# A change to a kernel

A Trainium2 kernel in raw Bass. Each change is traced through the code before it is run; then its result is given, and at the end why.

## The inputs

From the reference program:

~~~python
kernel_name = 'mk_prb_d1_jaxref_r8_7a434a'
_drawn_inputs = setup_inputs
def setup_inputs(seed: int=0):
    np.random.seed(seed)
    _w = jnp.asarray
    def _L0_attn_setup():
        import jax, jax.numpy as jnp
        import numpy as np
        B, N, D = (8, 128, 512)
        H = 8
        HEAD_DIM = D // H
        E = HEAD_DIM // H
        key = jax.random.key(seed)
        ks = jax.random.split(key, 7)
        s = 0.02
        return {'x': jax.random.normal(ks[0], (B, N, D), dtype=jnp.float32), 'Wqk_w': jax.random.normal(ks[1], (2 * HEAD_DIM, D), dtype=jnp.float32) * s, 'Wqk_b': jnp.zeros((2 * HEAD_DIM,), dtype=jnp.float32), 'Wv_w': jax.random.normal(ks[2], (HEAD_DIM, D), dtype=jnp.float32) * s, 'Wv_b': jnp.zeros((HEAD_DIM,), dtype=jnp.float32), 'Wo_w': jax.random.normal(ks[3], (D, HEAD_DIM), dtype=jnp.float32) * s, 'Wo_b': jnp.zeros((D,), dtype=jnp.float32)}
    _L0_attn_in = _L0_attn_setup()
    def _L0_ffn_setup():
        import jax, jax.numpy as jnp
        import numpy as np
        TOP_K = 2
        key = jax.random.key(seed)
        k0, k1, k2 = jax.random.split(key, 3)
        B, S, D, H, E = (4, 256, 512, 512, 8)
        sc = 1.0 / np.sqrt(D).astype(np.float32)
        x = jax.random.normal(k0, (B, S, D), dtype=jnp.float32)
        W_gate = jax.random.normal(k1, (D, E), dtype=jnp.float32) * sc
        b_gate = jnp.zeros((E,), dtype=jnp.float32)
        W_e = jax.random.normal(k2, (E, D, H), dtype=jnp.float32) * sc
        b_e = jnp.zeros((E, H), dtype=jnp.float32)
        return {'x': x, 'W_gate': W_gate, 'b_gate': b_gate, 'W_e': W_e, 'b_e': b_e}
    _L0_ffn_in = _L0_ffn_setup()
    _d = {'L0_attn_x': _L0_attn_in['x'], 'L0_attn_Wqk_w': _L0_attn_in['Wqk_w'], 'L0_attn_Wqk_b': _L0_attn_in['Wqk_b'], 'L0_attn_Wv_w': _L0_attn_in['Wv_w'], 'L0_attn_Wv_b': _L0_attn_in['Wv_b'], 'L0_attn_Wo_w': _L0_attn_in['Wo_w'], 'L0_attn_Wo_b': _L0_attn_in['Wo_b'], 'L0_ffn_W_gate': _L0_ffn_in['W_gate'], 'L0_ffn_b_gate': _L0_ffn_in['b_gate'], 'L0_ffn_W_e': _L0_ffn_in['W_e'], 'L0_ffn_b_e': _L0_ffn_in['b_e']}
    _x0 = _d['L0_attn_x']
    _d['L0_attn_x'] = jax.random.normal(jax.random.fold_in(jax.random.key(seed), 1), (4, 512, 512), dtype=_x0.dtype)
    del _x0
    return _d
def setup_inputs(seed=0):
    import zlib
    import numpy as np
    out = dict(_drawn_inputs(seed))
    spreads = {'L0_attn_Wqk_b': (0.0, 0.8),
     'L0_attn_Wv_b': (0.0, 0.8),
     'L0_attn_Wo_b': (0.0, 0.1),
     'L0_ffn_b_gate': (0.0, 0.1),
     'L0_ffn_b_e': (0.0, 0.1)}
    factors = {'L0_attn_Wqk_w': 8.0, 'L0_attn_Wv_w': 8.0, 'L0_attn_Wo_w': 8.0}
    for name, (base, spread) in spreads.items():
        noise = np.random.default_rng([zlib.crc32(name.encode()), seed]).standard_normal(out[name].shape)
        drawn = base * np.exp(spread * noise) if base else spread * noise
        out[name] = jnp.asarray(drawn.astype(out[name].dtype))
    for name, factor in factors.items():
        out[name] = (out[name] * factor).astype(out[name].dtype)
    return out
~~~

## The kernel

This version passes the check below. Parts that the changes do not touch are left out, as marked.

~~~python
from contextlib import ExitStack
import concourse.bass as bass
from concourse import mybir
F32 = mybir.dt.float32
F32R = mybir.dt.float32r
BF16 = mybir.dt.bfloat16
I32 = mybir.dt.int32
U32 = mybir.dt.uint32
ALU = mybir.AluOpType
ACT = mybir.ActivationFunctionType
AX = mybir.AxisListType
P = 128
B, N, D = 4, 512, 512
T = B * N
NT = T // P
KC = D // P
H, HE = 8, 8
HD = H * HE
G = 2
HG = H // G
NE, F = 8, 512
PW = 3 * HD + NE
QT = N // P
NS = (2 * T + NE * (P - 1)) // P
NSE = NS + NS % 2
NC = 2 * NT
EPS = 1e-5
VC = HE + 1
RI = 6
RW = 5
RS = 3
LG = 4
K_LAY, Q_LAY = (0, 2, 3, 0), (0, 1, 2, 3)
FREE_0, FREE_1 = NT, 2 * NT
ZERO_AT = FREE_0 + 1
COPY_AT = ZERO_AT, ZERO_AT + 2
SCORES_AT = ZERO_AT + 4
MAX_AT = SCORES_AT + HG * QT // 2 + 1
LAY_AT = FREE_1 + 1
K_AT, Q_AT = LAY_AT + QT - 1, LAY_AT + QT
assert SCORES_AT + H * QT // 2 <= NS and Q_AT < NS - 1
LAG = 2
def attention_and_experts(nc, x, wqk, bqk, wv, bv, wo, bo, wg, bg, we, be, out):
    x_rows = x.rearrange("b n d -> (b n) d")
    out_rows = out.rearrange("b n d -> (b n) d")
    xn_dram = nc.dram_tensor("xn_rows", (T, D), F32).ap()
    y_dram = nc.dram_tensor("expert_rows", (NS * P, F), F32).ap()
    ctx = ExitStack()
    with ctx:
        def sb(name, shape, dt, where=ctx):
            return where.enter_context(nc.sbuf_tensor(name, shape, dt))
        def sem(name):
            return ctx.enter_context(nc.semaphore(name))
        ident = sb("ident", [P, P], F32)
        before = sb("before", [P, P], BF16)
        ones = sb("ones", [P, P], BF16)
        ramp_i = sb("ramp_i", [P, P], I32)
        ramp = sb("ramp", [P, P], F32)
        part_i = sb("part_i", [P, 1], I32)
        part = sb("part", [P, 1], F32)
# ... lines 61 to 67 left out
        gather_i = sb("gather_i", [P, NS], I32)
# ... lines 69 to 71 left out
        top_i = sb("top_i", [P, NT, 8], U32)
        stats = sb("stats", [P, LG, 6], F32)
        mv = sb("mv", [P, NT, 2], F32)
        small = sb("small", [P, 8, NT], F32)
        row_max = sb("row_max", [P, 2, H, QT], F32)
        rows_era = ExitStack()
        row_in = sb("row_in", [P, RI, D], F32, rows_era)
        rows_era.close()
        rout = ExitStack()
        top_f = sb("top_f", [P, NT, 8], F32, rout)
        pick = sb("pick", [P, 2, NT, NE], F32, rout)
        mask = sb("mask", [P, NT + 1, NE], BF16, rout)
        place = sb("place", [P, NT + 1, NE], F32, rout)
        tiles_gt = sb("tiles_gt", [P, NE, NT], F32, rout)
        tri = sb("tri", [P, NE, NE], F32, rout)
        ecol = sb("ecol", [P, 4, NE], F32, rout)
        te_cmp = sb("te_cmp", [P, NS, NE], F32, rout)
        te_f = sb("te_f", [P, NS], F32, rout)
        slot_p = sb("slot_p", [P, 2, NT, NE], F32, rout)
        slot_f = sb("slot_f", [P, 2, NT], F32, rout)
        slot_r = sb("slot_r", [P, 2, 2, NT], I32, rout)
        slot_q = sb("slot_q", [P, 2, NC], F32, rout)
        hot_tile = sb("hot_tile", [P, NC, NSE], F32, rout)
        token_f = sb("token_f", [P, NT], F32, rout)
        rout.close()
        sb("row_in_place", [P, RI, D], F32)
        turned_era = ExitStack()
        t_hi = sb("t_hi", [P, 2, D], F32R, turned_era)
        t_lo = sb("t_lo", [P, 2, D], F32R, turned_era)
        turned_era.close()
        hot_row = sb("hot_row", [P, 3, 4, P], F32R)
        hot_val = sb("hot_val", [P, 3, 4, NSE], F32R)
# ... lines 104 to 111 left out
        lay_0 = sb("lay_0", [P, QT, G * P], F32)
# ... lines 113 to 140 left out
        ps_s = ctx.enter_context(nc.psum_tensor("ps_s", [P, RS, 512], F32))
        ps_t = ctx.enter_context(nc.psum_tensor("ps_t", [P, 2, 512], F32))
        ps_o = ctx.enter_context(nc.psum_tensor("ps_o", [P, 512], F32))
        ps_m = ctx.enter_context(nc.psum_tensor("ps_m", [P, 2, 512], F32))
# ... lines 145 to 147 left out
        pool_step = sem("pool_step")
        dve_step = sem("dve_step")
# ... lines 150 to 168 left out
        experts_known = sem("experts_known")
        hot_ready = sem("hot_ready")
        hot_used = sem("hot_used")
        tokens_found = sem("tokens_found")
        gather_ready = sem("gather_ready")
# ... lines 174 to 183 left out
        k_laid = [sem(f"k_laid{b}") for b in range(B)]
        q_laid = [sem(f"q_laid{b}") for b in range(B)]
# ... lines 186 to 205 left out
        def misc_plan(b, u):
            plan = {0: ([], []),
                    1: ([("o", b - 1, 1)], [("max", 0, 1)] if b == 0 else []),
                    2: ([("k", b + 2, 0)], [("max", b, 1)] if b >= 1 else []),
                    3: ([("turn", b - 1, 0)], [("k", b + 2, 1)]),
                    4: ([("out", b - 1, 0)], [("out", b - 1, 1)]),
                    5: ([("o", b, 0)], [("out", b - 1, 2)]),
                    6: ([("out", b - 1, 3)], [("max", b + 1, 0)]),
                    7: ([("q", b + 2, 0)], [("q", b + 2, 1)])}[u]
            return [[j for j in half if 0 <= j[1] < B] for half in plan]
        FIRST = [("k", 0, 0), ("k", 0, 1), ("q", 0, 0), ("q", 0, 1)]
        def tile_jobs(n):
            return {MAX_AT: [("max", 0, 0)], K_AT: [("k", 1, 0), ("k", 1, 1)], Q_AT: [("q", 1, 0), ("q", 1, 1)]}.get(n, [])
        def tile_scores(n):
            return range(2 * (n - SCORES_AT), 2 * (n - SCORES_AT) + 2) if 0 <= n - SCORES_AT < H * QT // 2 else ()
        LAST = [("o", B - 1, 1), ("turn", B - 1, 0)] + [("out", B - 1, i) for i in range(QT)]
        misc = list(FIRST)
        for n in range(NS):
            misc += tile_jobs(n)
        for b in range(B):
            for u in range(2 * HG):
                for half in misc_plan(b, u):
                    misc += half
        misc += LAST
        misc_no = {job: n for n, job in enumerate(misc)}
        def wait_kept(eng, job):
            m = misc_no[job]
            eng.wait_ge(misc_freed[m % 2], m // 2 + 1)
        def wait_filled(eng, job):
            eng.wait_ge(misc_filled, misc_no[job] + 1)
        def score_bank(n):
            if n < H * QT:
                return (ps_s[:, 2, :], ps_o[:])[n % 2]
            return ps_s[:, n % RS, :]
        def unit_scores(b, u):
            n = 2 * HG * b + u - LAG
            return divmod(n + H, H) if 0 <= n < H * (B - 1) else None
        wp_ps = ps_m[:].rearrange("p a (c n) -> p (a c) n", c=2)[:, :, 0:3 * HD]
        def lay_out(eng, step, steps, b, which, tiles=range(QT)):
            s, first, hi_at, lo_at, laid = ((0, 0.0, (2, 10), 18, q_laid[b]) if which == "q" else
                                            (1, 1.0, (2, 18), 10, k_laid[b]))
            exact = proj[:, QT * b:QT * (b + 1), 0:2 * HD].rearrange("p i (h e s) -> p i h e s", e=HE, s=2)[:, :, :, :, s]
            heads = lay[(Q_LAY if which == "q" else K_LAY)[b]][:].rearrange("p i (h c) -> p i h c", c=32)
            for i in tiles:
                for at in hi_at:
                    eng.tensor_copy(heads[:, i, :, at:at + HE].bitcast(F32R), exact[:, i]).then_inc(step, 1)
                eng.memset(heads[:, i, :, 0:2], first).then_inc(step, 1)
                steps[0] += 3
            eng.wait_ge(step, steps[0])
            for i in tiles:
                eng.tensor_tensor(heads[:, i, :, lo_at:lo_at + HE], exact[:, i], heads[:, i, :, hi_at[0]:hi_at[0] + HE],
                                  ALU.subtract).then_inc(laid, 1)
        block = ctx.enter_context(nc.Block())
        @block.sync
        def _(sp):
            def load_x(i):
                if i >= RI:
                    sp.wait_ge(xn_made, i - RI + 1)
                sp.dma_start(row_in[:, i % RI, :], x_rows[i * P:(i + 1) * P, :]).then_inc(x_in[i % RI], 16)
# ... lines 265 to 273 left out
            def load_w(c):
                if c >= RW:
                    sp.wait_ge(w_lo_made, c - RW + 1)
                e, half = divmod(c, 2)
                src = we[e].rearrange("(c p) h -> p c h", p=P)[:, 2 * half:2 * half + 2, :]
                sp.dma_start(stage[:, c % RW, :, :], src).then_inc(w_in[c % RW], 16)
            for i in range(2, RI):
                load_x(i)
            def row(ap):
                return ap.rearrange("(a d) -> a d", a=1).to_broadcast([P, ap.shape[0]])
# ... lines 284 to 299 left out
            sp.wait_ge(w_hi_made, 2 * NE)
            sp.dma_start(bias_e[:], be.rearrange("(a e) h -> a e h", a=1).to_broadcast([P, NE, F])).then_inc(bias_e_in, 16)
            def load_heads(b, g):
                wait_kept(sp, ("k", b, g))
                if b < 3:
                    sp.wait_ge(heads_zero[b], 2 * (g + 1) - (b == 1))
                    if b == 1:
                        sp.wait_ge(pair_zero, 1)
                else:
                    sp.wait_ge(logits_ready, (b - 2) * 2 * HG * HG)
                for j in range(HG):
                    rows = slice(32 * j, 32 * j + 32)
                    sp.dma_start(k_head[b % 3][rows, g * HG + j, :].bitcast(F32), k_t[b % 2][rows, g, :].bitcast(F32)).then_inc(heads_in[b % 3][g], 16)
# ... lines 313 to 319 left out
            def load_acc(i):
                sp.dma_start(acc[:, i, :], x_rows[i * P:(i + 1) * P, :]).then_inc(acc_in[i], 16)
            def store(i):
                wait_kept(sp, ("out", i // QT, i % QT))
                sp.dma_start(out_rows[i * P:(i + 1) * P, :], res[:, i % 4, :]).then_inc(res_out[i % 4], 16)
            load_heads(1, 1)
            sp.wait_ge(y_made, NS)
            for i in range(QT):
                load_acc(i)
# ... lines 329 to 339 left out
        def _(pool):
            steps = [0]
            def link(ins):
                steps[0] += 1
                ins.then_inc(pool_step, 1)
                pool.wait_ge(pool_step, steps[0])
            link(pool.memset(ident[:], 0.0))
            pool.affine_select(out=ident[:], in_=ident[:], compare_op=ALU.not_equal, fill=1.0, base=0,
# ... lines 348 to 352 left out
            link(pool.iota(ramp_i[:], pattern=[[1, P]], base=0, channel_multiplier=0))
            pool.tensor_copy(ramp[:], ramp_i[:]).then_inc(consts_ready, 1)
            link(pool.iota(part_i[:], pattern=[[0, 1]], base=0, channel_multiplier=1))
            pool.tensor_copy(part[:], part_i[:]).then_inc(consts_ready, 1)
            link(pool.memset(lower[:], 1.0))
            pool.affine_select(out=lower[:], in_=lower[:], compare_op=ALU.is_gt, fill=0.0, base=0,
                               pattern=[[1, NE], [-1, NE]], channel_multiplier=0).then_inc(consts_ready, 1)
            for c in range(2 * NE):
# ... lines 361 to 364 left out
                pool.tensor_tensor(w_split[:, e, 1, cs, :], stage[:, c % RW, :, :], w_split[:, e, 0, cs, :].bitcast(F32),
                                   ALU.subtract).then_inc(w_lo_made, 1)
            pool.wait_ge(w_hi_made, 2 * NE)
            pool.wait_ge(w_lo_made, 2 * NE)
            pool.wait_ge(projected, NT)
            pool.wait_ge(proj_kept, NT)
            link(pool.memset(lay_0[:], 0.0))
            lay_out(pool, pool_step, steps, 0, "k")
            for g in range(G):
                wait_filled(pool, ("k", 0, g))
            lay_out(pool, pool_step, steps, 0, "q")
            for s in range(4):
                pool.wait_ge(xn_out[s], 16 * NT // 4)
            pool.wait_ge(xn_made, NT)
            pool.wait_ge(gather_ready, 1)
            def gather(n):
                if n >= RI:
                    pool.wait_ge(rows_turned, n - RI + 1)
                pool.indirect_dma_start(row_in[:, n % RI, :], None, xn_dram,
                                        bass.IndirectOffsetOnAxis(ap=gather_i[:, n:n + 1], axis=0)).then_inc(rows_in[n % RI], 16)
            for n in range(RI):
                gather(n)
            pool.wait_ge(biases_in, 64)
            pool.tensor_scalar(bias_o[:], bias_o[:], 0.5, None, ALU.mult).then_inc(half_bias, 1)
            pool.wait_ge(half_bias, 1)
            for n in range(NS):
                if n == NS - 1:
                    pool.wait_ge(y_biased, NS)
                    pool.memset(k_head1[:, 2:4, :].bitcast(F32), 0.0).then_inc(heads_zero[1], 1)
                pool.wait_ge(y_relu, n + 1)
                pool.tensor_tensor(row_mid[:, n % 4, :], row_mid[:, n % 4, :], bias_o[:], ALU.add).then_inc(y_done, 1)
                if n + RI < NS:
                    gather(n + RI)
                if n == FREE_1 - 1:
                    pool.wait_ge(y_made, FREE_1)
                    pool.memset(lay_2[:], 0.0).then_inc(lay_zero, 1)
                    pool.memset(lay_1[:], 0.0).then_inc(lay_zero, 1)
            pool.wait_ge(y_made, NS)
            pool.wait_ge(y_biased, NS)
            for hs in (slice(4, 6), slice(6, 8)):
                pool.memset(k_head1[:, hs, :].bitcast(F32), 0.0).then_inc(heads_zero[1], 1)
            for h in range(0, H, 2):
                pool.memset(k_head2[:, h:h + 2, :].bitcast(F32), 0.0).then_inc(heads_zero[2], 1)
            wait_filled(pool, ("max", 0, 1))
            lay_out(pool, pool_step, steps, 3, "k")
            for s in range(4):
                pool.wait_ge(y_out[s], 16 * ((NS - s + 3) // 4))
            def add_rows(i, r, before_it, landed):
                pool.wait_ge(before_it[i], 16)
                pool.indirect_dma_start(acc[:, i, :], None, y_dram,
                                        bass.IndirectOffsetOnAxis(ap=slots_i[:, r, i:i + 1], axis=0),
                                        compute_op=ALU.add).then_inc(landed[i], 16)
            for i in range(NT + 2):
                if i < NT:
# ... lines 419 to 425 left out
        def _(act):
            act.wait_ge(consts_ready, 2)
            def split_w(c):
                e, half = divmod(c, 2)
                act.wait_ge(w_in[c % RW], 16 * (c // RW + 1))
                act.activation(w_split[:, e, 0, 2 * half:2 * half + 2, :], stage[:, c % RW, :, :],
                               ACT.Copy).then_inc(w_hi_made, 1)
            def hi(i):
                act.wait_ge(turned, i + 1)
                if i >= 2:
                    act.wait_ge(projected, i - 1)
                act.activation(t_hi[:, i % 2, :], ps_t[:, i % 2, :], ACT.Copy).then_inc(hi_made, 1)
            def root(g):
                act.wait_ge(var_ready, g + 1)
                act.activation(small[:, 1, LG * g:LG * (g + 1)], small[:, 0, LG * g:LG * (g + 1)], ACT.Sqrt).then_inc(root_ready, 1)
# ... lines 441 to 445 left out
            for i in range(NT):
# ... lines 447 to 450 left out
                if i == 1:
                    act.activation(wo_hi[:], ps_s[:, 2, :], ACT.Copy).then_inc(weights_split, 1)
                if i >= 4:
                    act.wait_ge(turned, i - 3)
# ... lines 455 to 463 left out
            def rows_high(n):
                act.wait_ge(rows_turned, n + 1)
                if n >= 2:
                    act.wait_ge(y_made, n - 1)
                act.activation(t_hi[:, n % 2, :], ps_t[:, n % 2, :], ACT.Copy).then_inc(rows_hi, 1)
            def relu(n):
                act.wait_ge(y_biased, n + 1)
                act.activation(row_mid[:, n % 4, :], row_mid[:, n % 4, :], ACT.Relu, scale=0.5).then_inc(y_relu, 1)
            def keep(kind, b, g):
                m = misc_no[(kind, b, g)]
                act.wait_ge(misc_filled, m + 1)
                if kind == "k":
                    if b >= 2:
                        for part in range(G):
                            act.wait_ge(heads_in[(b - 2) % 3][part], 16 * HG * ((b - 2) // 3 + 1))
                    dst = k_t[b % 2][:, g, :]
                elif kind == "q":
                    if b >= 3:
                        act.wait_ge(logits_ready, HG * 2 * HG * (b - 2))
                    dst = q_t[b % 3][:, g, :]
                elif kind == "max":
                    dst = q_t[b % 3][:, g, :]
                else:
                    if b >= 1:
                        wait_filled(act, ("out", b - 1, QT - 1))
                    dst = o_t[:]
                act.activation(dst, ps_m[:, m % 2, :], ACT.Copy).then_inc(misc_freed[m % 2], 1)
            KEPT = ("k", "q", "max", "turn")
            act.activation(small[:, 7, 0:1], eps_t[:], ACT.Exp).then_inc(exp_table, 1)
            for job in FIRST:
                keep(*job)
            for n in range(NS + 1):
                if n < NS:
                    rows_high(n)
                if n >= 1:
                    relu(n - 1)
                    for job in tile_jobs(n - 1):
                        keep(*job)
            def keep_o(b, g):
                act.wait_ge(pv_done, 2 * HG * b + HG * (g + 1))
                if 2 * b + g >= 2:
                    wait_filled(act, ("o", b - 1, g))
                act.activation(o_sum[:, g, :], ps_o[:], ACT.Copy).then_inc(o_kept, 1)
# ... lines 507 to 529 left out
        def _(dve):
            steps = [0]
            def link(ins):
                steps[0] += 1
                ins.then_inc(dve_step, 1)
                dve.wait_ge(dve_step, steps[0])
            dve.memset(ps_o[:], 0.0).then_inc(dve_step, 1)
            steps[0] += 1
            def moments(g):
                group = range(LG * g, LG * (g + 1))
                for i in group:
                    dve.wait_ge(x_in[i % RI], 16 * (i // RI + 1))
                    dve.bn_stats(stats[:, i % LG, :], row_in[:, i % RI, :]).then_inc(dve_step, 1)
                    steps[0] += 1
                base = steps[0] - LG
                for i in group:
                    dve.wait_ge(dve_step, base + i % LG + 1)
                    dve.bn_aggr(mv[:, i, :], stats[:, i % LG, :]).then_inc(dve_step, 1)
                    steps[0] += 1
# ... lines 549 to 551 left out
            def scales(g):
                ts = slice(LG * g, LG * (g + 1))
                d, r, a, c = (small[:, k, ts] for k in (0, 2, 3, 4))
                dve.wait_ge(var_ready, g + 1)
                dve.wait_ge(root_ready, g + 1)
                link(dve.reciprocal(r, small[:, 1, ts]))
                link(dve.tensor_tensor(a, r, r, ALU.mult))
                link(dve.tensor_tensor(c, a, d, ALU.mult))
                link(dve.tensor_scalar(a, c, -0.5, 1.5, ALU.mult, ALU.add))
                link(dve.tensor_tensor(small[:, 5, ts], r, a, ALU.mult))
                dve.scalar_tensor_tensor(out=small[:, 6, ts], in0=mv[:, ts, 0], scalar=-1.0,
                                         in1=small[:, 5, ts], op0=ALU.mult, op1=ALU.mult).then_inc(norm_ready, 1)
            def low(i):
                dve.wait_ge(hi_made, i + 1)
                if i >= 2:
                    dve.wait_ge(projected, i - 1)
                dve.tensor_tensor(t_lo[:, i % 2, :], ps_t[:, i % 2, :], t_hi[:, i % 2, :].bitcast(F32),
                                  ALU.subtract).then_inc(lo_made, 1)
            def keep_proj(i):
                dve.wait_ge(projected, i + 1)
                if i == 0:
                    dve.wait_ge(biases_in, 64)
                dve.tensor_tensor(proj[:, i, :], ps_s[:, i % 2, 0:PW], bias_p[:], ALU.add).then_inc(proj_kept, 1)
            def top(i):
                dve.wait_ge(proj_kept, i + 1)
                logits = proj[:, i, 3 * HD:PW]
                link(dve.max(top_v[:, i, :], logits))
                dve.max_index(top_i[:, i, :], top_v[:, i, :], logits).then_inc(dve_step, 1)
                steps[0] += 1
            moments(0)
            scales(0)
            dve.wait_ge(weights_turned, 1)
            dve.wait_ge(weights_split, 2)
            dve.tensor_tensor(wp_lo[:, :, 0:3 * HD], wp_ps, wp_hi[:, :, 0:3 * HD].bitcast(F32), ALU.subtract).then_inc(weights_split, 1)
            dve.tensor_tensor(wp_lo[:, :, 3 * HD:PW], gate_w[:], wp_hi[:, :, 3 * HD:PW].bitcast(F32),
                              ALU.subtract).then_inc(weights_split, 1)
            for i in range(NT):
                low(i)
# ... lines 590 to 593 left out
                if i == 1:
                    dve.wait_ge(weights_split, 5)
                    dve.tensor_tensor(wo_lo[:], ps_s[:, 2, :], wo_hi[:].bitcast(F32), ALU.subtract).then_inc(weights_split, 1)
                if i >= 1:
                    keep_proj(i - 1)
                if i >= 1:
                    top(i - 1)
            keep_proj(NT - 1)
            top(NT - 1)
            dve.wait_ge(dve_step, steps[0])
            link(dve.tensor_copy(top_f[:], top_i[:]))
            dve.wait_ge(consts_ready, 6)
            ramp8 = ramp[:, 0:NE].unsqueeze(1).to_broadcast([P, NT, NE])
            for r in range(2):
                ins = dve.tensor_tensor(pick[:, r], ramp8, top_f[:, :, r:r + 1].to_broadcast([P, NT, NE]), ALU.is_equal)
                ins.then_inc(dve_step, 1)
                steps[0] += 1
            dve.memset(mask[:, NT, :], 0.0).then_inc(mask_ready, 1)
            dve.wait_ge(dve_step, steps[0])
            dve.tensor_tensor(mask[:, 0:NT, :], pick[:, 0], pick[:, 1], ALU.add).then_inc(mask_ready, 1)
            link(dve.tensor_scalar(token_f[:], ramp[:, 0:NT], float(P), None, ALU.mult))
            link(dve.tensor_scalar(token_f[:], token_f[:], part[:, 0:1], None, ALU.add))
            dve.wait_ge(counted, 1)
            ps_c = ps_s[:, 0, 0:(NT + 1) * NE].rearrange("p (i e) -> p i e", e=NE)
            thresholds = ramp[:, 0:NT].unsqueeze(1).to_broadcast([P, NE, NT])
            link(dve.scalar_tensor_tensor(out=tiles_gt[:], in0=ps_c[:, NT, :].unsqueeze(2).to_broadcast([P, NE, NT]), scalar=1.0 / P,
                                          in1=thresholds, op0=ALU.mult, op1=ALU.is_gt))
            link(dve.tensor_reduce(ecol[:, 1, :], tiles_gt[:], AX.X, ALU.add))
            link(dve.tensor_tensor(tri[:], lower[:], ecol[:, 1:2, :].to_broadcast([P, NE, NE]), ALU.mult))
            link(dve.tensor_reduce(ecol[:, 2, :], tri[:], AX.X, ALU.add))
            link(dve.tensor_scalar(ecol[:, 0, :], ecol[:, 2, :], float(P), None, ALU.mult))
            link(dve.tensor_tensor(place[:, 0:NT, :], ps_c[:, 0:NT, :], ecol[:, 0:1, :].to_broadcast([P, NT, NE]), ALU.add))
            for r in range(2):
                dve.tensor_tensor(slot_p[:, r], place[:, 0:NT, :], pick[:, r], ALU.mult).then_inc(dve_step, 1)
            steps[0] += 2
            dve.wait_ge(dve_step, steps[0])
            link(dve.tensor_reduce(slot_f[:], slot_p[:], AX.X, ALU.add))
            link(dve.tensor_copy(slots_i[:], slot_f[:]))
            dve.tensor_scalar(slot_r[:, 0], slots_i[:], P - 1, None, ALU.bitwise_and).then_inc(dve_step, 1)
            dve.tensor_scalar(slot_r[:, 1], slots_i[:], P.bit_length() - 1, None, ALU.arith_shift_right).then_inc(dve_step, 1)
            steps[0] += 2
            dve.wait_ge(dve_step, steps[0])
            link(dve.tensor_copy(slot_q[:], slot_r[:].rearrange("p a r i -> p a (r i)")))
            link(dve.tensor_tensor(hot_tile[:], ramp[:, 0:NSE].unsqueeze(1).to_broadcast([P, NC, NSE]),
                                   slot_q[:, 1, :].unsqueeze(2).to_broadcast([P, NC, NSE]), ALU.is_equal))
            for c in range(0, NC, 4):
                at, i = (c // 4) % 3, c % NT
                if c >= 12:
                    dve.wait_ge(hot_used, c // 4 - 2)
                dve.tensor_tensor(hot_val[:, at], hot_tile[:, c:c + 4, :], token_f[:, i:i + 4].unsqueeze(2).to_broadcast([P, 4, NSE]),
                                  ALU.mult).then_inc(hot_ready, 1)
                dve.tensor_tensor(hot_row[:, at], ramp[:].unsqueeze(1).to_broadcast([P, 4, P]),
                                  slot_q[:, 0, c:c + 4].unsqueeze(2).to_broadcast([P, 4, P]), ALU.is_equal).then_inc(hot_ready, 1)
            link(dve.tensor_tensor(ecol[:, 3, :], ecol[:, 1, :], ecol[:, 2, :], ALU.add))
            link(dve.tensor_tensor(te_cmp[:], ecol[:, 3:4, :].to_broadcast([P, NS, NE]),
                                   ramp[:, 0:NS].unsqueeze(2).to_broadcast([P, NS, NE]), ALU.is_le))
            link(dve.tensor_reduce(te_f[:], te_cmp[:], AX.X, ALU.add))
            dve.tensor_scalar(expert_i[:], te_f[:], float(NE - 1), None, ALU.min).then_inc(experts_known, 1)
            dve.wait_ge(tokens_found, 1)
            dve.tensor_copy(gather_i[:], ps_s[:, 1, 0:NS]).then_inc(gather_ready, 1)
            def rows_low(n):
                dve.wait_ge(rows_hi, n + 1)
                dve.tensor_tensor(t_lo[:, n % 2, :], ps_t[:, n % 2, :], t_hi[:, n % 2, :].bitcast(F32),
                                  ALU.subtract).then_inc(rows_lo, 1)
            dve.wait_ge(experts_known, 1)
            dve.wait_ge(bias_e_in, 16)
            def maximum(b, h, i):
                n = QT * (H * b + h) + i
                dve.wait_ge(scores_ready, n + 1)
                if b >= 2 and h == 0 and i == 0:
                    dve.wait_ge(max_laid, 2 * (b - 1))
                dve.tensor_reduce(row_max[:, b % 2, h, i:i + 1], score_bank(n), AX.X, ALU.max).then_inc(max_done, 1)
            def lay_max(b, g):
                dve.wait_ge(max_done, QT * (H * b + HG * (g + 1)))
                dve.wait_ge(q_laid[b], QT)
                mx = row_max[:, b % 2, HG * g:HG * (g + 1), :].rearrange("p h i -> p i h")
                heads = lay[Q_LAY[b]][:].rearrange("p i (h c) -> p i h c", c=32)[:, :, HG * g:HG * (g + 1), :]
                link(dve.tensor_scalar(heads[:, :, :, 0].bitcast(F32R), mx, -1.0, None, ALU.mult))
                dve.scalar_tensor_tensor(out=heads[:, :, :, 1], in0=mx, scalar=-1.0, in1=heads[:, :, :, 0],
                                         op0=ALU.mult, op1=ALU.subtract).then_inc(max_laid, 1)
            for n in range(NS + 1):
                if n < NS:
                    rows_low(n)
                if n >= 1:
# ... lines 678 to 681 left out
                    dve.tensor_tensor(row_mid[:, (n - 1) % 4, :], ps_s[:, (n - 1) % 2, :], bias_e[:, bass.ds(e, 1), :].rearrange("p a h -> p (a h)"),
                                      ALU.add).then_inc(y_biased, 1)
                    if 0 <= n - ZERO_AT < 4:
                        hs = slice(2 * (n - ZERO_AT), 2 * (n - ZERO_AT) + 2)
                        dve.memset(k_head0[:, hs, :].bitcast(F32), 0.0).then_inc(heads_zero[0], 1)
                    for s in tile_scores(n - 1):
                        maximum(0, s // QT, s % QT)
                    if n == MAX_AT:
                        lay_max(0, 0)
                    if 0 <= n - LAY_AT < QT:
                        dve.wait_ge(lay_zero, 2)
                        for which in ("k", "q"):
                            lay_out(dve, dve_step, steps, 1, which, (n - LAY_AT,))
            dve.wait_ge(y_biased, NS)
            dve.memset(k_head1[:, 0:2, :].bitcast(F32), 0.0).then_inc(pair_zero, 1)
            lay_max(0, 1)
            dve.memset(v_ones[:, :, :, HE:VC], float(HD) ** 0.5).then_inc(v_laid, 1)
            for b in range(B):
                ts = slice(QT * b, QT * (b + 1))
                dve.tensor_copy(v_ones[:, ts, :, 0:HE],
                                proj[:, ts, 2 * HD:3 * HD].rearrange("p i (h e) -> p i h e", e=HE)).then_inc(v_laid, 1)
            link(dve.memset(lay_3[:], 0.0))
            lay_out(dve, dve_step, steps, 2, "k")
            wait_filled(dve, ("k", 1, 1))
            lay_out(dve, dve_step, steps, 2, "q")
            def lay_o(b, g):
# ... lines 708 to 715 left out
                for i in range(QT - 1):
                    dve.tensor_tensor(exact[:, i], sums[:, i, :, 0:HE], o_inv[:, i, :].unsqueeze(2).to_broadcast([P, HG, HE]), ALU.mult).then_inc(dve_step, 1)
                    steps[0] += 1
                i = QT - 1
                dve.tensor_tensor(exact[:, i], sums[:, i, :, 0:HE], o_inv[:, i, :].unsqueeze(2).to_broadcast([P, HG, HE]), ALU.mult).then_inc(misc_freed[m % 2], 1)
                dve.wait_ge(dve_step, steps[0])
                dve.wait_ge(misc_freed[m % 2], m // 2 + 1)
                link(dve.tensor_copy(o_tok[:, :, cs].bitcast(F32R), o_exact[:, :, cs]))
                dve.tensor_tensor(o_tok[:, :, HD + g * HG * HE:HD + (g + 1) * HG * HE], o_exact[:, :, cs],
                                  o_tok[:, :, cs], ALU.subtract).then_inc(o_laid, 1)
            def result(b, i):
                n = QT * b + i
                m = misc_no[("out", b, i)]
                dve.wait_ge(yb_in[n], 16)
                if n >= 4:
                    dve.wait_ge(res_out[n % 4], 16 * (n // 4))
                dve.wait_ge(misc_filled, m + 1)
                dve.tensor_tensor(res[:, n % 4, :], ps_m[:, m % 2, :], acc[:, n, :], ALU.add).then_inc(misc_freed[m % 2], 1)
            def serve(jobs):
                for kind, b, g in jobs:
                    if kind == "o":
                        lay_o(b, g)
                    elif kind == "out":
                        result(b, g)
# ... lines 740 to 752 left out
        def _(pe):
# ... lines 754 to 763 left out
            def turn(i):
                pe.wait_ge(xn_made, i + 1)
                if i >= 2:
                    pe.wait_ge(lo_made, i - 1)
                for c in range(KC):
                    mm = pe.transpose(ps_t[:, i % 2, c * P:(c + 1) * P], row_mid[:, i % 4, c * P:(c + 1) * P], ident[:])
                mm.then_inc(turned, 1)
# ... lines 771 to 789 left out
            def fill(kind, b, g):
                m = misc_no[(kind, b, g)]
                if m >= 2:
                    pe.wait_ge(misc_freed[m % 2], m // 2)
                bank = ps_m[:, m % 2, :]
                if kind in ("k", "q", "max"):
                    if kind == "k":
                        pe.wait_ge(k_laid[b], QT)
                    elif kind == "q":
                        pe.wait_ge(q_laid[b], QT)
                    else:
                        pe.wait_ge(max_laid, 2 * b + g + 1)
                    src = lay[(K_LAY if kind == "k" else Q_LAY)[b]]
                    for i in range(QT):
                        mm = pe.transpose(bank[:, i * P:(i + 1) * P], src[:, i, g * P:(g + 1) * P], ident[:])
                elif kind == "o":
                    pe.wait_ge(o_kept, 2 * b + g + 1)
                    for i in range(QT):
                        mm = pe.transpose(bank[:, i * P:(i + 1) * P], o_sum[:, g, i * P:(i + 1) * P], ident[:])
                elif kind == "turn":
                    pe.wait_ge(o_laid, 2 * b + 2)
                    for i in range(QT):
                        mm = pe.transpose(bank[:, i * P:(i + 1) * P], o_tok[:, i, :], ident[:])
                else:
                    wait_kept(pe, ("turn", b, 0))
                    ts = slice(g * P, (g + 1) * P)
                    pe.matmul(bank, o_t[:, ts], wo_hi[:], start=True, stop=False)
                    mm = pe.matmul(bank, o_t[:, ts], wo_lo[:], start=False, stop=True)
                mm.then_inc(misc_filled, 1)
# ... lines 819 to 831 left out
            def logits(b, u, j):
                g, kt = divmod(u, QT)
                n = HG * (2 * HG * b + u) + j
                if n >= 2:
                    pe.wait_ge(exp_done, n - 1)
                if kt == 0 and j == 0:
                    wait_kept(pe, ("max", b, g))
                pe.matmul(ps_t[:, n % 2, :], k_head[b % 3][:, g * HG + j, kt * P:(kt + 1) * P], q_t[b % 3][:, g, :],
                          start=True, stop=True).then_inc(logits_ready, 1)
# ... lines 841 to 855 left out
            pe.matmul(counts[:, :, :], before[:], mask[:, :, :], start=True, stop=False)
            for i in range(NT):
                later = NT - i
                mm = pe.matmul(counts[:, i + 1:NT + 1, :], ones[:], mask[:, i:i + 1, :].to_broadcast([P, later, NE]),
                               start=False, stop=(i == NT - 1))
            mm.then_inc(counted, 1)
            for job in FIRST[:2]:
                fill(*job)
            for c in range(NC):
                if c % 4 == 0:
                    pe.wait_ge(hot_ready, 2 * (c // 4 + 1))
                at = (c // 4) % 3, c % 4
                mm = pe.matmul(ps_s[:, 1, 0:NSE], hot_row[:, at[0], at[1], :], hot_val[:, at[0], at[1], :], start=(c == 0), stop=(c == NC - 1))
                if c % 4 == 3 and c < NC - 1:
                    mm.then_inc(hot_used, 1)
            mm.then_inc(tokens_found, 1)
            for job in FIRST[2:]:
                fill(*job)
            def turn_rows(n):
                pe.wait_ge(rows_in[n % RI], 16 * (n // RI + 1))
                if n >= 2:
                    pe.wait_ge(rows_lo, n - 1)
                for c in range(KC):
                    mm = pe.transpose(ps_t[:, n % 2, c * P:(c + 1) * P], row_in[:, n % RI, c * P:(c + 1) * P], ident[:])
                mm.then_inc(rows_turned, 1)
            pe.wait_ge(experts_known, 1)
            pe.wait_ge(w_hi_made, 2 * NE)
            pe.wait_ge(w_lo_made, 2 * NE)
            turn_rows(0)
            for n in range(NS):
# ... lines 886 to 902 left out
                for job in tile_jobs(n):
                    fill(*job)
            pe.wait_ge(rows_lo, NS)
            for b in range(B):
                for u in range(2 * HG):
# ... lines 908 to 923 left out
_INS = ['L0_attn_x', 'L0_attn_Wqk_w', 'L0_attn_Wqk_b', 'L0_attn_Wv_w', 'L0_attn_Wv_b', 'L0_attn_Wo_w', 'L0_attn_Wo_b',
        'L0_ffn_W_gate', 'L0_ffn_b_gate', 'L0_ffn_W_e', 'L0_ffn_b_e']
_OUTS = [((B, N, D), 'float32')]
def kernel(**inputs):
# ... lines 928 to 933 left out
    for name in _INS:
        a = _np.ascontiguousarray(inputs[name])
        arrays[f"in_{name}_dram"] = a
        args.append(nc.dram_tensor(f"in_{name}_dram", a.shape, _mybir.dt.from_np(a.dtype), kind="ExternalInput").ap())
    for i, (shape, dtype) in enumerate(_OUTS):
        dt = _mybir.dt.from_np(_np.dtype(dtype))
        args.append(nc.dram_tensor(f"out_{i}_dram", shape, dt, kind="ExternalOutput").ap())
# ... lines 941 to 944 left out
~~~

## The check

Each version is built for the chip and then run in the instruction-level simulator with its race detector on. The run must end, and the outputs must be finite and agree with the reference within bounds. A version can fail by a data race, a semaphore race, a deadlock, NaN or inf, wrong values, a read of memory that it has not written, or a refusal by the build. The simulator fills memory that was never written with NaN and refuses most reads of bytes that still belong to an earlier tile.

## Change 1, to the kernel above

~~~diff
--- before.py
+++ after.py
@@ -32,12 +32,13 @@
 LG = 4
 K_LAY, Q_LAY = (0, 2, 3, 0), (0, 1, 2, 3)
 FREE_0, FREE_1 = NT, 2 * NT
+K0_AT, Q0_AT = 6, 10
 ZERO_AT = FREE_0 + 1
 COPY_AT = ZERO_AT, ZERO_AT + 2
 SCORES_AT = ZERO_AT + 4
 MAX_AT = SCORES_AT + HG * QT // 2 + 1
 LAY_AT = FREE_1 + 1
-K_AT, Q_AT = LAY_AT + QT - 1, LAY_AT + QT
+K_AT, Q_AT = LAY_AT + 1, LAY_AT + 2
 assert SCORES_AT + H * QT // 2 <= NS and Q_AT < NS - 1
 LAG = 2
 def attention_and_experts(nc, x, wqk, bqk, wv, bv, wo, bo, wg, bg, we, be, out):
@@ -78,7 +79,8 @@
         row_in = sb("row_in", [P, RI, D], F32, rows_era)
         rows_era.close()
         rout = ExitStack()
-        top_f = sb("top_f", [P, NT, 8], F32, rout)
+        sb("rows_first", [P, 3, D], F32, rout)
+        top_f = sb("top_f", [P, 2, NT], F32, rout)
         pick = sb("pick", [P, 2, NT, NE], F32, rout)
         mask = sb("mask", [P, NT + 1, NE], BF16, rout)
         place = sb("place", [P, NT + 1, NE], F32, rout)
@@ -91,7 +93,6 @@
         slot_f = sb("slot_f", [P, 2, NT], F32, rout)
         slot_r = sb("slot_r", [P, 2, 2, NT], I32, rout)
         slot_q = sb("slot_q", [P, 2, NC], F32, rout)
-        hot_tile = sb("hot_tile", [P, NC, NSE], F32, rout)
         token_f = sb("token_f", [P, NT], F32, rout)
         rout.close()
         sb("row_in_place", [P, RI, D], F32)
@@ -213,13 +214,12 @@
                     6: ([("out", b - 1, 3)], [("max", b + 1, 0)]),
                     7: ([("q", b + 2, 0)], [("q", b + 2, 1)])}[u]
             return [[j for j in half if 0 <= j[1] < B] for half in plan]
-        FIRST = [("k", 0, 0), ("k", 0, 1), ("q", 0, 0), ("q", 0, 1)]
         def tile_jobs(n):
-            return {MAX_AT: [("max", 0, 0)], K_AT: [("k", 1, 0), ("k", 1, 1)], Q_AT: [("q", 1, 0), ("q", 1, 1)]}.get(n, [])
+            return {K0_AT: [("k", 0, 0), ("k", 0, 1)], Q0_AT: [("q", 0, 0), ("q", 0, 1)], MAX_AT: [("max", 0, 0)], K_AT: [("k", 1, 0), ("k", 1, 1)], Q_AT: [("q", 1, 0), ("q", 1, 1)]}.get(n, [])
         def tile_scores(n):
             return range(2 * (n - SCORES_AT), 2 * (n - SCORES_AT) + 2) if 0 <= n - SCORES_AT < H * QT // 2 else ()
         LAST = [("o", B - 1, 1), ("turn", B - 1, 0)] + [("out", B - 1, i) for i in range(QT)]
-        misc = list(FIRST)
+        misc = []
         for n in range(NS):
             misc += tile_jobs(n)
         for b in range(B):
@@ -241,20 +241,18 @@
             n = 2 * HG * b + u - LAG
             return divmod(n + H, H) if 0 <= n < H * (B - 1) else None
         wp_ps = ps_m[:].rearrange("p a (c n) -> p (a c) n", c=2)[:, :, 0:3 * HD]
-        def lay_out(eng, step, steps, b, which, tiles=range(QT)):
+        def lay_out(eng, step, steps, b, which):
             s, first, hi_at, lo_at, laid = ((0, 0.0, (2, 10), 18, q_laid[b]) if which == "q" else
                                             (1, 1.0, (2, 18), 10, k_laid[b]))
             exact = proj[:, QT * b:QT * (b + 1), 0:2 * HD].rearrange("p i (h e s) -> p i h e s", e=HE, s=2)[:, :, :, :, s]
             heads = lay[(Q_LAY if which == "q" else K_LAY)[b]][:].rearrange("p i (h c) -> p i h c", c=32)
-            for i in tiles:
-                for at in hi_at:
-                    eng.tensor_copy(heads[:, i, :, at:at + HE].bitcast(F32R), exact[:, i]).then_inc(step, 1)
-                eng.memset(heads[:, i, :, 0:2], first).then_inc(step, 1)
-                steps[0] += 3
+            for at in hi_at:
+                eng.tensor_copy(heads[:, :, :, at:at + HE].bitcast(F32R), exact).then_inc(step, 1)
+            eng.memset(heads[:, :, :, 0:2], first).then_inc(step, 1)
+            steps[0] += 3
             eng.wait_ge(step, steps[0])
-            for i in tiles:
-                eng.tensor_tensor(heads[:, i, :, lo_at:lo_at + HE], exact[:, i], heads[:, i, :, hi_at[0]:hi_at[0] + HE],
-                                  ALU.subtract).then_inc(laid, 1)
+            eng.tensor_tensor(heads[:, :, :, lo_at:lo_at + HE], exact, heads[:, :, :, hi_at[0]:hi_at[0] + HE],
+                              ALU.subtract).then_inc(laid, 1)
         block = ctx.enter_context(nc.Block())
         @block.sync
         def _(sp):
@@ -368,11 +366,6 @@
             pool.wait_ge(w_lo_made, 2 * NE)
             pool.wait_ge(projected, NT)
             pool.wait_ge(proj_kept, NT)
-            link(pool.memset(lay_0[:], 0.0))
-            lay_out(pool, pool_step, steps, 0, "k")
-            for g in range(G):
-                wait_filled(pool, ("k", 0, g))
-            lay_out(pool, pool_step, steps, 0, "q")
             for s in range(4):
                 pool.wait_ge(xn_out[s], 16 * NT // 4)
             pool.wait_ge(xn_made, NT)
@@ -383,10 +376,13 @@
                 pool.indirect_dma_start(row_in[:, n % RI, :], None, xn_dram,
                                         bass.IndirectOffsetOnAxis(ap=gather_i[:, n:n + 1], axis=0)).then_inc(rows_in[n % RI], 16)
             for n in range(RI):
+                if n == 3:
+                    pool.wait_ge(experts_known, 1)
                 gather(n)
             pool.wait_ge(biases_in, 64)
             pool.tensor_scalar(bias_o[:], bias_o[:], 0.5, None, ALU.mult).then_inc(half_bias, 1)
             pool.wait_ge(half_bias, 1)
+            link(pool.memset(lay_0[:], 0.0))
             for n in range(NS):
                 if n == NS - 1:
                     pool.wait_ge(y_biased, NS)
@@ -395,6 +391,11 @@
                 pool.tensor_tensor(row_mid[:, n % 4, :], row_mid[:, n % 4, :], bias_o[:], ALU.add).then_inc(y_done, 1)
                 if n + RI < NS:
                     gather(n + RI)
+                if n == 1:
+                    lay_out(pool, pool_step, steps, 0, "k")
+                if n == K0_AT + 1:
+                    wait_filled(pool, ("k", 0, 1))
+                    lay_out(pool, pool_step, steps, 0, "q")
                 if n == FREE_1 - 1:
                     pool.wait_ge(y_made, FREE_1)
                     pool.memset(lay_2[:], 0.0).then_inc(lay_zero, 1)
@@ -490,8 +491,6 @@
                 act.activation(dst, ps_m[:, m % 2, :], ACT.Copy).then_inc(misc_freed[m % 2], 1)
             KEPT = ("k", "q", "max", "turn")
             act.activation(small[:, 7, 0:1], eps_t[:], ACT.Exp).then_inc(exp_table, 1)
-            for job in FIRST:
-                keep(*job)
             for n in range(NS + 1):
                 if n < NS:
                     rows_high(n)
@@ -601,18 +600,13 @@
             keep_proj(NT - 1)
             top(NT - 1)
             dve.wait_ge(dve_step, steps[0])
-            link(dve.tensor_copy(top_f[:], top_i[:]))
+            link(dve.tensor_copy(top_f[:], top_i[:, :, 0:2].rearrange("p i r -> p r i")))
             dve.wait_ge(consts_ready, 6)
-            ramp8 = ramp[:, 0:NE].unsqueeze(1).to_broadcast([P, NT, NE])
-            for r in range(2):
-                ins = dve.tensor_tensor(pick[:, r], ramp8, top_f[:, :, r:r + 1].to_broadcast([P, NT, NE]), ALU.is_equal)
-                ins.then_inc(dve_step, 1)
-                steps[0] += 1
+            link(dve.tensor_tensor(pick[:], ramp[:, 0:NE].unsqueeze(1).unsqueeze(1).to_broadcast([P, 2, NT, NE]),
+                                   top_f[:].unsqueeze(3).to_broadcast([P, 2, NT, NE]), ALU.is_equal))
             dve.memset(mask[:, NT, :], 0.0).then_inc(mask_ready, 1)
-            dve.wait_ge(dve_step, steps[0])
             dve.tensor_tensor(mask[:, 0:NT, :], pick[:, 0], pick[:, 1], ALU.add).then_inc(mask_ready, 1)
-            link(dve.tensor_scalar(token_f[:], ramp[:, 0:NT], float(P), None, ALU.mult))
-            link(dve.tensor_scalar(token_f[:], token_f[:], part[:, 0:1], None, ALU.add))
+            link(dve.tensor_scalar(token_f[:], ramp[:, 0:NT], float(P), part[:, 0:1], ALU.mult, ALU.add))
             dve.wait_ge(counted, 1)
             ps_c = ps_s[:, 0, 0:(NT + 1) * NE].rearrange("p (i e) -> p i e", e=NE)
             thresholds = ramp[:, 0:NT].unsqueeze(1).to_broadcast([P, NE, NT])
@@ -623,10 +617,7 @@
             link(dve.tensor_reduce(ecol[:, 2, :], tri[:], AX.X, ALU.add))
             link(dve.tensor_scalar(ecol[:, 0, :], ecol[:, 2, :], float(P), None, ALU.mult))
             link(dve.tensor_tensor(place[:, 0:NT, :], ps_c[:, 0:NT, :], ecol[:, 0:1, :].to_broadcast([P, NT, NE]), ALU.add))
-            for r in range(2):
-                dve.tensor_tensor(slot_p[:, r], place[:, 0:NT, :], pick[:, r], ALU.mult).then_inc(dve_step, 1)
-            steps[0] += 2
-            dve.wait_ge(dve_step, steps[0])
+            link(dve.tensor_tensor(slot_p[:], place[:, 0:NT, :].unsqueeze(1).to_broadcast([P, 2, NT, NE]), pick[:], ALU.mult))
             link(dve.tensor_reduce(slot_f[:], slot_p[:], AX.X, ALU.add))
             link(dve.tensor_copy(slots_i[:], slot_f[:]))
             dve.tensor_scalar(slot_r[:, 0], slots_i[:], P - 1, None, ALU.bitwise_and).then_inc(dve_step, 1)
@@ -634,23 +625,20 @@
             steps[0] += 2
             dve.wait_ge(dve_step, steps[0])
             link(dve.tensor_copy(slot_q[:], slot_r[:].rearrange("p a r i -> p a (r i)")))
-            link(dve.tensor_tensor(hot_tile[:], ramp[:, 0:NSE].unsqueeze(1).to_broadcast([P, NC, NSE]),
-                                   slot_q[:, 1, :].unsqueeze(2).to_broadcast([P, NC, NSE]), ALU.is_equal))
-            for c in range(0, NC, 4):
-                at, i = (c // 4) % 3, c % NT
-                if c >= 12:
+            for c in range(NC):
+                at, i = ((c // 4) % 3, c % 4), c % NT
+                if c >= 12 and c % 4 == 0:
                     dve.wait_ge(hot_used, c // 4 - 2)
-                dve.tensor_tensor(hot_val[:, at], hot_tile[:, c:c + 4, :], token_f[:, i:i + 4].unsqueeze(2).to_broadcast([P, 4, NSE]),
-                                  ALU.mult).then_inc(hot_ready, 1)
-                dve.tensor_tensor(hot_row[:, at], ramp[:].unsqueeze(1).to_broadcast([P, 4, P]),
-                                  slot_q[:, 0, c:c + 4].unsqueeze(2).to_broadcast([P, 4, P]), ALU.is_equal).then_inc(hot_ready, 1)
+                dve.tensor_scalar(hot_val[:, at[0], at[1], :], ramp[:, 0:NSE], slot_q[:, 1, c:c + 1], token_f[:, i:i + 1],
+                                  ALU.is_equal, ALU.mult).then_inc(hot_ready, 1)
+                dve.tensor_scalar(hot_row[:, at[0], at[1], :], ramp[:], slot_q[:, 0, c:c + 1], None, ALU.is_equal).then_inc(hot_ready, 1)
+            dve.wait_ge(tokens_found, 1)
+            dve.tensor_copy(gather_i[:], ps_s[:, 1, 0:NS]).then_inc(gather_ready, 1)
             link(dve.tensor_tensor(ecol[:, 3, :], ecol[:, 1, :], ecol[:, 2, :], ALU.add))
             link(dve.tensor_tensor(te_cmp[:], ecol[:, 3:4, :].to_broadcast([P, NS, NE]),
                                    ramp[:, 0:NS].unsqueeze(2).to_broadcast([P, NS, NE]), ALU.is_le))
             link(dve.tensor_reduce(te_f[:], te_cmp[:], AX.X, ALU.add))
             dve.tensor_scalar(expert_i[:], te_f[:], float(NE - 1), None, ALU.min).then_inc(experts_known, 1)
-            dve.wait_ge(tokens_found, 1)
-            dve.tensor_copy(gather_i[:], ps_s[:, 1, 0:NS]).then_inc(gather_ready, 1)
             def rows_low(n):
                 dve.wait_ge(rows_hi, n + 1)
                 dve.tensor_tensor(t_lo[:, n % 2, :], ps_t[:, n % 2, :], t_hi[:, n % 2, :].bitcast(F32),
@@ -665,7 +653,7 @@
                 dve.tensor_reduce(row_max[:, b % 2, h, i:i + 1], score_bank(n), AX.X, ALU.max).then_inc(max_done, 1)
             def lay_max(b, g):
                 dve.wait_ge(max_done, QT * (H * b + HG * (g + 1)))
-                dve.wait_ge(q_laid[b], QT)
+                dve.wait_ge(q_laid[b], 1)
                 mx = row_max[:, b % 2, HG * g:HG * (g + 1), :].rearrange("p h i -> p i h")
                 heads = lay[Q_LAY[b]][:].rearrange("p i (h c) -> p i h c", c=32)[:, :, HG * g:HG * (g + 1), :]
                 link(dve.tensor_scalar(heads[:, :, :, 0].bitcast(F32R), mx, -1.0, None, ALU.mult))
@@ -688,10 +676,10 @@
                         maximum(0, s // QT, s % QT)
                     if n == MAX_AT:
                         lay_max(0, 0)
-                    if 0 <= n - LAY_AT < QT:
+                    if n == LAY_AT:
                         dve.wait_ge(lay_zero, 2)
                         for which in ("k", "q"):
-                            lay_out(dve, dve_step, steps, 1, which, (n - LAY_AT,))
+                            lay_out(dve, dve_step, steps, 1, which)
             dve.wait_ge(y_biased, NS)
             dve.memset(k_head1[:, 0:2, :].bitcast(F32), 0.0).then_inc(pair_zero, 1)
             lay_max(0, 1)
@@ -794,9 +782,9 @@
                 bank = ps_m[:, m % 2, :]
                 if kind in ("k", "q", "max"):
                     if kind == "k":
-                        pe.wait_ge(k_laid[b], QT)
+                        pe.wait_ge(k_laid[b], 1)
                     elif kind == "q":
-                        pe.wait_ge(q_laid[b], QT)
+                        pe.wait_ge(q_laid[b], 1)
                     else:
                         pe.wait_ge(max_laid, 2 * b + g + 1)
                     src = lay[(K_LAY if kind == "k" else Q_LAY)[b]]
@@ -859,18 +847,13 @@
                 mm = pe.matmul(counts[:, i + 1:NT + 1, :], ones[:], mask[:, i:i + 1, :].to_broadcast([P, later, NE]),
                                start=False, stop=(i == NT - 1))
             mm.then_inc(counted, 1)
-            for job in FIRST[:2]:
-                fill(*job)
             for c in range(NC):
-                if c % 4 == 0:
-                    pe.wait_ge(hot_ready, 2 * (c // 4 + 1))
+                pe.wait_ge(hot_ready, 2 * (c + 1))
                 at = (c // 4) % 3, c % 4
                 mm = pe.matmul(ps_s[:, 1, 0:NSE], hot_row[:, at[0], at[1], :], hot_val[:, at[0], at[1], :], start=(c == 0), stop=(c == NC - 1))
                 if c % 4 == 3 and c < NC - 1:
                     mm.then_inc(hot_used, 1)
             mm.then_inc(tokens_found, 1)
-            for job in FIRST[2:]:
-                fill(*job)
             def turn_rows(n):
                 pe.wait_ge(rows_in[n % RI], 16 * (n // RI + 1))
                 if n >= 2:
~~~

### Trace

1. Hunks in diff order.
   - `K0_AT, Q0_AT = 6, 10` are new; `K_AT, Q_AT` change.
   - `rout` gains `rows_first`, shrinks `top_f`, loses `hot_tile`.
   - `FIRST` goes; its four jobs enter `tile_jobs`.
   - `lay_out` takes all tiles in one instruction, so `k_laid`/`q_laid` rise by 1, not by QT.
   - Pool: the lay_0 memset moves to just before the tile loop and its `lay_out` calls into the loop, and gathers 0-2 precede an `experts_known` wait.
   - ACT and PE lose their FIRST loops.
   - DVE: `top_f`, `pick`, `token_f`, `slot_p` and the hot loop are rewritten; `gather_i` moves ahead of the expert table; batch 1 is laid at one tile.
   - PE: `hot_ready` is waited per column.

2. Constants. NT=16, NS=(4096+1016)//128=39, NSE=40, ZERO_AT=17, SCORES_AT=21, MAX_AT=30, LAY_AT=33, K_AT=34, Q_AT=35. The assert holds: 37<=39 and 35<38. `misc` is k00=0, k01=1, q00=2, q01=3, max00=4, k1=5,6, q1=7,8, the same numbering as with FIRST, so later parities of `misc_freed` and ps_m banks do not move.

3. Does `rout` still fit under the 12288 bytes of `row_in_place`? Bytes: rows_first 6144, top_f 128, pick 1024, mask 272, place 544, tiles_gt 512, tri 256, ecol 128, te_cmp 1248, te_f 156, slot_p 1024, slot_f 128, slot_r 256, slot_q 256, token_f 64. The sum is 12140. Rounding each to 32 gives 12160, to 64 gives 12288. None passes the end, so `hot_row` behind it is not overlapped.

4. Do gathers 0-2 land on live routing data? `row_in[:, 0:3, :]` is bytes 0-6143, exactly `rows_first`, which nobody uses. The first live tensor, `top_f`, starts at 6144, in slot 3. Gathers 3-5 follow `pool.wait_ge(experts_known, 1)`, raised by the `expert_i` instruction, the last reader of `te_f`; `te_cmp` and `ecol` were linked before it. `slot_q` and `token_f` are last read by the hot loop; PE waits `hot_ready` 64, raises `tokens_found`, DVE waits it and raises `gather_ready`, which Pool waits. `mask` is read by the count matmuls, which precede `counted`. Ordered.

5. Now the routing tensors occupy slots 3-5 of the x rows. Can DVE write `top_f` while x rows there are still read? DVE has passed `keep_proj(15)`, hence `projected` 16, which rests on `turn(15)` and its `xn_made` 16. The moments are DVE's own, with semaphore waits. Closed.

6. Hot loop by hand. c=0: at=(0,0); two writes, `hot_ready` 2, and PE waits 2. c=12: at=(0,0) again, DVE waits `hot_used` 1, raised by the matmul of c=3. c=28: slot 7%3=1, last used by c=16..19, needing `hot_used` 5, raised at c=19. c=31: PE waits 64, DVE raises 2*32=64. No DVE wait asks for more than 5 of the 7 increments. Values: `(ramp == slot_q) * token_f[c%16]`, as `hot_tile` times token before; `slot_q` is flattened (r i), so c=16 is r=1, i=0. Both pointer scalars are float32; the Trainium skill requires two [P, 1] scalars to share a dtype. Both are linked before use.

7. Other routing rewrites. `top_f` takes `top_i[:, :, 0:2]` as (r, i), and `pick[:, r, i, e]` compares `top_f[r, i]` with e. `pick` is linked before `mask`. `token_f` is ramp*128+part in one instruction, with `consts_ready` 6 waited above. `slot_p[r]` is place times `pick[r]`. Are three free dims legal for a two-input op? The Trainium skill's DVE scalar-operand page names the layout as three 3-D patterns, and its SBUF page counts partitions apart through `num_active_channels`, so [2, 16, 8] and [4, 8, 8] fit.

8. `gather_i` now precedes `experts_known`. Could PE overwrite ps_s bank 1 first, or wait in a circle? PE raises `tokens_found` before waiting `experts_known`, and DVE needs nothing from Pool in between. The next use of bank 1 is tile 1, which needs `turn_rows(1)`, a gather and therefore `gather_ready`. No circle.

9. lay_out. Each call makes three step increments (two copies, one memset) and adds 3, then one subtraction raising `laid` to 1. The printed waits, in `fill` and `lay_max`, all ask 1. `heads` strides 256, 32, 1 and `exact` strides 200, 16, 2 cover the four tiles as the per-tile form did. The read after write is closed by `eng.wait_ge(step, steps[0])`. Any wait in the unprinted lines cannot be checked.

10. lay_0 on Pool: could it deadlock? Pool memsets and links before the loop, and at n=1 (after `y_relu` 2 and `gather(7)`) lays k. PE reaches tile 6, waits `k_laid[0]` 1, fills m=0 and 1. ACT keeps them at its trip 7, after `relu(6)`. Pool at n=7 needs `y_relu` 8, which comes from PE tile 7, past the fill; then `misc_filled` 2 is met and q overwrites lay_0 only after the k transposes completed. PE at tile 10 waits `q_laid[0]` and `misc_freed` 1 in each bank, from the ACT keeps at trip 7. Tile 30: m=4 waits `misc_freed[0]` 2, from ACT trip 11. All of these point backward.

11. Batch 1. Pool at n=31 waits `y_made` 32 and zeroes lay_2 and lay_1; DVE at n=33 waits `lay_zero` 2, then lays both. PE tile 34 waits `k_laid[1]`; m=5 needs `misc_freed[1]` 2 and m=6 `misc_freed[0]` 3, from max00 kept at ACT trip 31. Tile 35: m=7 needs k10 kept at ACT trip 35, which rests on rows of tile 35 and on `y_biased` 35. Where PE turns the next tile's rows is not printed; the adjacent pair 36, 37 before had the same distance. k_t[1] and q_t[1] are written earlier, yet still behind `y_made` 32 through `lay_zero`.

12. Does removing FIRST drop a needed wait? `load_heads(0, g)` keeps `wait_kept` and cannot finish before `heads_zero[0]`, raised from DVE trip 17 on, well after tile 6. ps_m's first fill now comes later than the weight split. The Pool waits on `w_lo_made`, `projected` and `proj_kept` stay ahead of the lay_0 memset.

13. Weighing. No traced place yields a fault. The riskiest new access is the early gathers into live routing space, closed by `rows_first` covering exactly slots 0-2 and by `if n == 3: pool.wait_ge(experts_known, 1)`. What remains open is unprinted waits on the laid semaphores and unprinted tile order. The forecast is a pass.

Verdict before the run: it passes the check (chance of passing: 86 in 100).

### Result

The version passed the check. It also gave the right result on a Trainium2 chip.

## Why change 1 passed

A near version failed with a data race:

~~~text
RaceCondition: Single-core race (core 0)
WRITE(row_in) without proper synchronization with prior op READ(ecol) which is DVE instruction #211, but this WRITE is only synchronized with DVE instructions through #210. The current op is SDMA packets on SWDGE queue 0 (qPoolDynamic) engines 0,1,2,3,4,5,6,7,8,9,10,11,12,13,14,15 (#1 on engine 0).
Prior Instruction I-1930 : DVE TensorTensor out=[dt.float32@ecol_set+24:[[32, 128], [1, 8]]] in=[dt.float32@ecol_set+8:[[32, 128], [1, 8]], dt.float32@ecol_set+16:[[32, 128], [1, 8]]] op=AluOpType.add  update:S[dve_step]++1
[cut]
~~~

From that version to this one:

~~~diff
--- before.py
+++ after.py
@@ -80,4 +80,5 @@
         rows_era.close()
         rout = ExitStack()
+        sb("rows_first", [P, 3, D], F32, rout)
         top_f = sb("top_f", [P, 2, NT], F32, rout)
         pick = sb("pick", [P, 2, NT, NE], F32, rout)
@@ -376,4 +377,6 @@
                                         bass.IndirectOffsetOnAxis(ap=gather_i[:, n:n + 1], axis=0)).then_inc(rows_in[n % RI], 16)
             for n in range(RI):
+                if n == 3:
+                    pool.wait_ge(experts_known, 1)
                 gather(n)
             pool.wait_ge(biases_in, 64)
~~~

The easiest place to break is the reuse of the `row_in` bytes. `gather_i` is now copied, and `gather_ready` raised, before DVE has built the expert table. Pool's gathers may therefore write rows while `ecol`, `te_cmp` and `te_f`, which share those bytes, are still in use.

Two additions close this. `sb("rows_first", [P, 3, D], F32, rout)` fills bytes 0 to 6143, exactly slots 0 to 2, so the first three gathers hit nothing live. `if n == 3: pool.wait_ge(experts_known, 1)` holds the other gathers until the `expert_i` instruction, last reader of the table, has completed.

The near version lacked both. Its message names a `row_in` write racing with the read of `ecol` by the add into `ecol[:, 3, :]`, DVE #211, with order known only through #210, likely the `gather_i` copy that raises `gather_ready`. By the printed shapes `ecol` then began about 2736 bytes in, inside slot 1, so gather 1 is the likely writer. Now it begins at about 8880, in slot 4, behind the wait.

The deciding rule comes from the message and the code: a DMA write into reused bytes must be ordered after their last reader, and of DVE's own instructions `gather_ready` covers only those that precede it.

The trace in hindsight. The forecast was right. Step 4 decided it: it placed `rows_first` on slots 0 to 2 and tied the later gathers to `experts_known`, the very lines the near version lacks. Step 3's sum, 12140 bytes, recounts correctly, and so do the `hot_ready` 64, `hot_used` 5 and `misc_freed` counts of steps 6, 10 and 11. Steps 8, 9 and 11 rested partly on left-out lines: the tile matmuls, unseen waits on `k_laid` and `q_laid`, and where PE turns the next tile's rows. The simulator pass settles those doubts for the checker; the correct result on the chip shows no harm in that run.

To carry over. When a semaphore that releases a DMA into reused SBUF bytes is raised earlier, list every later reader and writer of those bytes on the raising engine, and those on any engine whose work the raising engine now waits for only after the raise. Check that each is either outside the DMA's slots or covered by another wait.
